# A change to a kernel

A Trainium2 kernel in Tile for eight cores. Each change is traced through the code before it is run; then its result is given, and at the end why.

## The inputs

From the reference program:

~~~python
kernel_name = 'mk_prb_d2_jaxref_r8_179cee'
~~~

The reference program's inputs, by name, type and shape, before any split over the cores:

~~~text
L0_attn_x: bfloat16 [4, 1024, 128]
L0_attn_w_kv_down: bfloat16 [128, 128]
L0_attn_w_kv_up: bfloat16 [128, 2048]
L0_attn_w_q: bfloat16 [128, 1024]
L0_attn_w_out: bfloat16 [1024, 128]
L0_ffn_w_gate: bfloat16 [352, 128]
L0_ffn_w_up: bfloat16 [352, 128]
L0_ffn_w_down: bfloat16 [128, 352]
L1_attn_wq: bfloat16 [128, 128]
L1_attn_bq: bfloat16 [128]
L1_attn_wk: bfloat16 [128, 128]
L1_attn_bk: bfloat16 [128]
L1_attn_wv: bfloat16 [128, 128]
L1_attn_bv: bfloat16 [128]
L1_attn_wo: bfloat16 [128, 128]
L1_attn_bo: bfloat16 [128]
L1_attn_rel_bias: bfloat16 [32, 16]
L1_ffn_W1: bfloat16 [512, 128]
L1_ffn_b1: bfloat16 [512]
L1_ffn_W2: bfloat16 [128, 512]
L1_ffn_b2: bfloat16 [128]
~~~

## The kernel

This version passes the check below. Parts that the changes do not touch are left out, as marked.

~~~python
import numpy as np
from concourse import bass, mybir
from concourse.libnrt import (
    PhysicalAddress,
    get_dma_mask_from_physical,
    logical_to_physical_core_id,
    TRN2_NUM_CORES_PER_NODE as NODE,
)
AF = mybir.ActivationFunctionType
ALU = mybir.AluOpType
AX = mybir.AxisListType
F32, F32R, F16, BF, U32, I32 = (mybir.dt.float32, mybir.dt.float32r, mybir.dt.float16, mybir.dt.bfloat16, mybir.dt.uint32, mybir.dt.int32)
GROUPS = [list(range(8))]
NEG = -1.0e30
S8 = float(np.sqrt(8.0))
EXPMASK = 0x7F800000
SHIFT = 25.0
RC_HI, RC_LO = 1e27, 1e-35
def input_shard_spec():
    b = ("core_a", "core_b")
    return {
        "L0_attn_x": (b, None, None),
        "L0_attn_w_q": (None, "hbm"),
        "L0_attn_w_out": ("hbm", None),
        "L0_ffn_w_gate": ("hbm", None),
        "L0_ffn_w_up": ("hbm", None),
        "L0_ffn_w_down": (None, "hbm"),
    }
def _phys(arm, rank):
    base = arm.logical - arm.logical % 8
    return logical_to_physical_core_id((base + rank) % NODE, arm.node_id_4, trn_type="TRN2")
def _route(arm, dst_rank):
    pd = _phys(arm, dst_rank)
    return dict(
        dma_engine_mask=get_dma_mask_from_physical(arm.pa.phys % NODE, pd),
        pid=PhysicalAddress.from_phys(pd).pnc,
        routing_id=arm.pa.rid,
    )
def _n_engines(arm, src, dst):
    return bin(get_dma_mask_from_physical(_phys(arm, src), _phys(arm, dst))).count("1")
def _buckets():
    r = np.arange(-127, 257)
    n = r
    nf = np.maximum(n, 1).astype(np.float32)
    large = 16 + (np.log(nf / np.float32(16)) / np.float32(np.log(8.0)) * np.float32(16)).astype(np.int32)
    large = np.minimum(large, 31)
    return np.maximum(np.where(n < 16, n, large), 0)
def kernel(tc, ins, outs):
    nc = tc.nc
    out = outs[0]
    mm = nc.tensor.matmul
    V, A, G = nc.vector, nc.scalar, nc.gpsimd
    import ml_dtypes
    eye = np.eye(128)
    kk, qq = np.meshgrid(np.arange(128), np.arange(128), indexing="ij")
# ... lines 56 to 96 left out
    with ExitStack() as es:
        cp = es.enter_context(tc.sbuf_pool(name="cp", bufs=1))
        wk2 = es.enter_context(tc.sbuf_pool(name="wk2", bufs=2))
        dr = es.enter_context(tc.tile_pool(name="dr", bufs=1, space=bass.MemoryType.DRAM))
        def T(shape, dt, name, tag=None):
            return cp.tile(shape, dt, name=name, tag=tag or name)
        wt = T([128, 512], BF, "wt")
# ... lines 104 to 149 left out
        flip = T([128, 2, 128], F16, "flip")
# ... lines 151 to 169 left out
        with nc.allow_non_contiguous_dma(reason="bias columns"):
# ... lines 171 to 188 left out
        def l1_zeros():
            for t in (twq, twk, qLt, kLt, qRt, kRt, *mpad):
                G.memset(t[:], 0.0)
            nc.sync.dma_start(out=qLt[0:5].rearrange("r a b c -> r (a b c)"), in_=c_qL[:, :])
            nc.sync.dma_start(out=kLt[0:5].rearrange("r a b c -> r (a b c)"), in_=c_kL[:, :])
            nc.sync.dma_start(out=qRt[0:5], in_=c_qR[bass.ds(h_s * 5, 5), :])
            nc.sync.dma_start(out=kRt[0:5], in_=c_kR[:, :])
        def l1_ones():
            G.memset(v1[:], 0.0)
            G.memset(v1[:, :, :, 8:9], 1.0)
        def ln_mv(src, n, nm):
            st = T([128, n, 6], F32, nm + "st")
            mv = T([128, n, 2], F32, nm + "mv")
            for t in range(n):
                V.bn_stats(out=st[:, t, :], in_=src(t))
                V.bn_aggr(out=mv[:, t, :], in_=st[:, t, :])
            return mv
        def ln_eps(mv, n, nm):
            v = T([128, n], F32, nm + "v")
            V.tensor_scalar(out=v[:], in0=mv[:, :, 1], scalar1=1e-5, scalar2=None, op0=ALU.add)
            return v
        def ln_rs(mv, n, nm):
            r = T([128, n], F32, nm + "r")
            G.tensor_tensor(out=r[:], in0=ln_eps(mv, n, nm)[:], in1=mhalf[:, 0:n], op=ALU.pow)
            return r
        def quant(x3, P, nb, out3, nm):
            bc = lambda ap: ap.unsqueeze(2).to_broadcast([P, nb, 16])
            sc = T([P, nb], F32, nm + "sc")
            y = wk2.tile([P, nb, 16], F32, tag="qy", name=nm + "y")
            def scale():
                am = T([P, nb], F32, nm + "am")
                V.tensor_reduce(out=am[:], in_=x3, axis=AX.X, op=ALU.max, apply_absolute_value=True)
                V.tensor_scalar(out=sc[:], in0=am[:], scalar1=float(np.float32(1.0 / 6.0)), scalar2=1e-12, op0=ALU.mult, op1=ALU.max)
                rc = T([P, nb], F32, nm + "rc")
                V.tensor_scalar(out=rc[:], in0=sc[:], scalar1=1.0 + 2.0**-22, scalar2=None, op0=ALU.mult)
                V.reciprocal(rc[:], rc[:])
                G.tensor_tensor(out=y[:], in0=x3, in1=bc(rc[:]), op=ALU.mult)
            def round_():
                K = wk2.tile([P, nb, 16], F32, tag="qK", name=nm + "K")
                V.tensor_scalar(out=K[:].bitcast(U32), in0=y[:].bitcast(U32), scalar1=EXPMASK, scalar2=None, op0=ALU.bitwise_and)
                V.tensor_scalar(out=K[:], in0=K[:], scalar1=1.0, scalar2=1.5 * 2.0**22, op0=ALU.max, op1=ALU.mult)
                V.tensor_tensor(out=y[:], in0=y[:], in1=K[:], op=ALU.add)
                V.tensor_tensor(out=y[:], in0=y[:], in1=K[:], op=ALU.subtract)
                G.tensor_tensor(out=out3, in0=y[:], in1=bc(sc[:]), op=ALU.mult)
            return scale, round_
        blk = lambda i: slice(128 * i, 128 * i + 128)
        def warm(o):
            n = o.shape[-1]
            mm(o, wt[:, 0:128], wt[:, 0:n], start=True, stop=True)
        with tc.collective(replica_groups=GROUPS, shared_outs=[rx[:], gat[:]], sems=6) as cc:
            l0 = ExitStack()
            order = lambda: tc.manual_schedule(engines={mybir.EngineType.PE, mybir.EngineType.DVE, mybir.EngineType.Activation})
            ps0 = l0.enter_context(tc.psum_pool(name="ps0", bufs=2))
            pp0 = l0.enter_context(tc.sbuf_pool(name="pp0", bufs=5))
            def big(name):
                return ps0.tile([128, 1024], F32, tag="st", bufs=3, name=name)
            def small(name, dt=F32, tag="m"):
                return ps0.tile([128, 512 if dt in (F32, F32R) else 1024], dt, tag=tag, bufs=1, name=name)
            xn = T([128, 8, 128], F32, "xn", "x32")
            xn16 = T([128, 8, 128], F16, "xn16", "x16")
            xnT = T([128, 1024], F16, "xnT", "xT")
            latT = T([128, 1024], F16, "latT")
            qT = T([128, 4, 1024], F16, "qT", "qT")
            kT = T([128, 4, 1024], F16, "kT", "kT")
# ... lines 253 to 255 left out
            rcs = T([128, 8, 8], F32, "rcs")
            half = lambda n: slice(512 * n, 512 * n + 512)
            toks = lambda t, n: slice(128 * t, 128 * (t + n))
            def norm0(ts, mv, r):
                for i, t in enumerate(ts):
                    last = V.tensor_scalar(out=xn16[:, t, :], in0=xb[:, t, :], scalar1=mv[:, i, 0:1], scalar2=r[:, i : i + 1], op0=ALU.subtract, op1=ALU.mult)
                return last
            def norm32(ts, mv, r):
                for i, t in enumerate(ts):
                    G.tensor_scalar(out=xn[:, t, :], in0=xb[:, t, :], scalar1=mv[:, i, 0:1], scalar2=r[:, i : i + 1], op0=ALU.subtract, op1=ALU.mult)
            def copy(eng, out, in_):
                (V.tensor_copy if eng is V else A.copy)(out=out, in_=in_)
            def front_t(t0, n):
                pt = small("pxT", F16)
                for i in range(n):
                    nc.tensor.transpose(pt[:, blk(i)], xn16[:, t0 + i, :], id16[:])
                A.copy(out=xnT[:, toks(t0, n)], in_=pt[:, 0 : 128 * n])
            def front_l(t0, n, eng, pre=0):
                p = small("plat", tag="m" if n == 4 else "po")
                for _ in range(pre):
                    warm(p[:, 0:512])
                mm(p[:, 0 : 128 * n], wkvd[:], xnT[:, toks(t0, n)], start=True, stop=True)
                copy(eng, latT[:, toks(t0, n)], p[:, 0 : 128 * n])
            def front_qk(dst, wsb, src, t0, n, c0, eng, scale=None):
                w = 128 if n == 1 else 512
                m = 512 // w if n == 1 else 2
                p = big("pqk")
                for d in range(m):
                    mm(p[:, w * d : w * d + 128 * n], wsb[:, blk(c0 + d)], src[:, toks(t0, n)], start=True, stop=True)
                o, i = dst[:, c0 : c0 + m, toks(t0, n)], p[:, 0 : w * m].rearrange("p (c n) -> p c n", c=m)[:, :, 0 : 128 * n]
                if scale:
                    A.mul(o, i, scale)
                else:
                    copy(eng, o, i)
            front_q = lambda t0, n, c0: front_qk(qT, wq0, xnT, t0, n, c0, A, 0.125)
            front_k = lambda t0, n, c0, eng: front_qk(kT, wkv[:, 0], latT, t0, n, c0, eng)
            def front_v(t, eng):
                p = big("pv")
                for d in range(2):
                    mm(p[:, half(d)], latT[:, blk(t + d)], wkv[:, 1, :], start=True, stop=True)
                copy(eng, v0[:, t : t + 2, :, 0:64], p[:].rearrange("p (t h d) -> p t h d", t=2, h=8))
            def rows(par):
                return slice(64 * par, 64 * par + 64)
            def normalise(j, po, k, hs):
                n = po.shape[1]
                V.reciprocal(rcs[:, j, k : k + n], po[:, :, 64])
                V.tensor_tensor(out=o16s[j][:].rearrange("p a b d -> p (a b) d")[:, hs, :], in0=po[:, :, 0:64], in1=rcs[:, j, k : k + n].unsqueeze(2).to_broadcast([128, n, 64]), op=ALU.mult)
            o16s = {}
            def true_banks(j, par):
                hs = [2 * c + par for c in range(4)]
                off = [(h, i) for h in hs for i in range(j)]
                return [[(h, j) for h in hs]] + [off[4 * b : 4 * b + 4] for b in range(len(off) // 4)]
            def true_max(j):
                mp = wk2.tile([128, 8, 8], F32, tag="mp", name="mp")
# ... lines 310 to 327 left out
            def true_scores(j, mt, par):
                pus = {}
                for b in range(j + 1):
# ... lines 331 to 338 left out
                    pu = wk2.tile([128, 512], BF, tag="put", name="put")
# ... lines 340 to 343 left out
            def true_values(j, par, pus, tag):
                if par == 0:
                    o16s[j] = wk2.tile([128, 2, 4, 64], F16, tag="o16", name="o16")
                po = big("po") if tag == "big" else small("po", tag=tag)
                po3 = po[:, 0:260].rearrange("p (h d) -> p h d", h=4)
                for c in range(4):
                    h = 2 * c + par
                    for i in range(j + 1):
                        mm(po3[:, c, :], pus[(h, i)], v0[:, i, h, :], start=(i == 0), stop=(i == j))
                normalise(j, po3, 4 * par, slice(par, 8, 2))
            def transpose_o(j, cs=range(4), tag="m"):
                p = small("poT", F16, tag=tag)
                for c in cs:
                    nc.tensor.transpose(p[:, blk(c)], o16s[j][:, c // 2, 2 * (c % 2) : 2 * (c % 2) + 2, :].rearrange("p a b -> p (a b)") , id16[:])
                sl = slice(128 * cs[0], 128 * cs[-1] + 128)
                V.tensor_copy(oT[:, j, sl], p[:, sl])
            mbig = T([128, 15, 128], BF, "mbig")
            def mask_table():
                G.memset(mbig[:, 0:7, :], 0.0)
                G.tensor_copy(mbig[:, 7, :], mskN)
                G.memset(mbig[:, 8:15, :], NEG)
            def true_pair(j, c):
                qf = wk2.tile([128, 128], F16, tag="qf", bufs=1, name="qf")
                V.tensor_copy(qf[:], qT[:, bass.ds(c, 1), bass.ds(128 * j, 128)].rearrange("p a b -> p (a b)"))
                kf = pp0.tile([128, 1024], F16, tag="pu", name="kf")
# ... lines 369 to 371 left out
                for par in range(2):
# ... lines 373 to 376 left out
                    nm = wk2.tile([128, 1], F32, tag="nmf", name="nmf")
                    V.tensor_reduce(out=nm[:], in_=tl[:], axis=AX.X, op=ALU.max, negate=True)
                    pu = pp0.tile([128, 1024], BF, tag="pu", name="puf")
# ... lines 380 to 383 left out
                    puT = pp0.tile([128, 1024], BF, tag="pu", name="putf")
# ... lines 385 to 387 left out
                rcf = wk2.tile([128, 2], F32, tag="rcf", name="rcf")
                V.reciprocal(rcf[:], po3[:, :, 64])
                of = wk2.tile([128, 2, 64], F16, tag="of", name="of")
# ... lines 391 to 394 left out
            def true_finish(j):
                pf = small("pff")
                for c in range(4):
                    mm(pf[:, 0:128], oT[:, bass.ds(j, 1), blk(c)].rearrange("p a b -> p (a b)"), wo0[:, c, :], start=(c == 0), stop=False)
                for a in range(2):
                    mm(pf[:, 0:128], hqT[:, a, bass.ds(128 * j, 128)], wdT[:, a, :], start=False, stop=(a == 1))
                V.tensor_copy(tx[:, bass.ds(j, 1), :].rearrange("p a b -> p (a b)"), pf[:, 0:128])
            pend = []
            pos = {}
            def unit(j, c):
# ... lines 405 to 418 left out
                pu = pp0.tile([128, 2, w], BF, tag="pu", name="pu")
# ... lines 420 to 423 left out
            def drain(n=0):
                while len(pend) > n:
                    j, c, pu = pend.pop(0)
                    if c == 0:
                        o16s[j] = wk2.tile([128, 2, 4, 64], F16, tag="o16", name="o16")
# ... lines 429 to 439 left out
            late = []
            def attend(*todo):
                for j, c, *work in todo:
                    unit(j, c)
                    drain(1)
                    for w in work:
                        w()
                    if late and late[0] < j and c:
                        transpose_o(late.pop(0))
            def residual(sl):
                n = sl.stop - sl.start
                o = bass.ds(h_g * 4 + sl.start, n) if sl.start < 4 else bass.ds(sl.start - h_g * 4, n)
                G.tensor_tensor(out=xs[:, o, :], in0=xb[:, sl, :], in1=tx[:, sl, :], op=ALU.add)
            def finish_mm(pf, j, cs, ffn, first, last):
                todo = [(hqT[:, a, blk(j)], wdT[:, a, :]) for a in range(2) if ffn] + [(oT[:, j, blk(c)], wo0[:, c, :]) for c in cs]
                for n, (l, r) in enumerate(todo):
                    mm(pf, l, r, start=(first and n == 0), stop=(last and n == len(todo) - 1))
            def finish_out(pf, js):
                sl = slice(js[0], js[-1] + 1)
                V.tensor_copy(tx[:, sl, :], pf[:, 0 : 128 * len(js)].rearrange("p (a b) -> p a b", b=128))
                if js[-1] < 7:
                    residual(sl)
            def finish0(*js):
                pf = small("pf")
                for n, j in enumerate(js):
                    finish_mm(pf[:, blk(n)], j, range(4), True, True, True)
                finish_out(pf, js)
# ... lines 467 to 474 left out
            def ffn_wgt():
                p = small("pwg", F32R)
                for a in range(4):
                    nc.tensor.transpose(p[:, 88 * a : 88 * a + 88], wguq[:, a, :], id32r[0:88, 0:88])
                V.tensor_copy(wguT[:], p[:, 0:352])
            def ffn_wdt():
                p = small("pwd", F16)
                for a in range(2):
                    nc.tensor.transpose(p[0:88, blk(a)], wdq[:, 88 * a : 88 * a + 88], id16[:])
                V.tensor_copy(wdT[:], p[0:88, 0:256].rearrange("p (a b) -> p a b", a=2))
            hqT = T([88, 2, 1024], F16, "hqT")
            fx = {}
            def ffn_x(n):
                xq = fx["xq", n] = wk2.tile([128, 4, 128], F32R, tag="xq", bufs=1, name="xq")
                fx["qx", n] = quant(xn[:, 4 * n : 4 * n + 4, :].rearrange("p a (n s) -> p (a n) s", s=16), 128, 32, xq[:].rearrange("p a (n s) -> p (a n) s", s=16), f"qx{n}")
                fx["qx", n][0]()
            def ffn_xt(n):
                xqT = fx["xqT", n] = wk2.tile([128, 512], F32R, tag="xqT", bufs=1, name="xqT")
                p = small("pxq", F32R)
                for t in range(4):
                    nc.tensor.transpose(p[:, blk(t)], fx["xq", n][:, t, :], id32r[:])
                V.tensor_copy(xqT[:], p[:])
                fx["hid", n] = wk2.tile([128, 4, 176], F32, tag="hid", bufs=1, name="hid")
            def ffn_gu(n, t):
                xqT, hid = fx["xqT", n], fx["hid", n]
                p = big("pgu")
                p3 = p[:].rearrange("p (t n) -> p t n", t=2)
                for d in range(2):
                    mm(p3[:, d, 0:352], xqT[:, blk(t + d)], wguT[:], start=True, stop=True)
                th = wk2.tile([128, 2, 176], F32, tag="th", name="th")
                A.activation(th[:], p3[:, :, 0:176], AF.Tanh, scale=0.5)
                sg = wk2.tile([128, 2, 176], F32, tag="sg", name="sg")
                V.scalar_tensor_tensor(out=sg[:], in0=th[:], scalar=1.0, in1=p3[:, :, 0:176], op0=ALU.add, op1=ALU.mult)
                V.scalar_tensor_tensor(out=hid[:, t : t + 2, :], in0=sg[:], scalar=0.5, in1=p3[:, :, 176:352], op0=ALU.mult, op1=ALU.mult)
            def ffn_h(n):
                hq = fx["hq", n] = wk2.tile([128, 4, 176], F16, tag="hq", bufs=1, name="hq")
                fx["qh", n] = quant(fx["hid", n][:].rearrange("p a (n s) -> p (a n) s", s=16), 128, 44, hq[:].rearrange("p a (n s) -> p (a n) s", s=16), f"qh{n}")
                fx["qh", n][0]()
            def ffn_ht(n):
                p = small("phq", F16)
                for a in range(2):
                    for t in range(4):
                        nc.tensor.transpose(p[0:88, blk(4 * a + t)], fx["hq", n][:, t, 88 * a : 88 * a + 88], id16[:])
                V.tensor_copy(hqT[:, :, 512 * n : 512 * n + 512], p[0:88, :].rearrange("p (a n) -> p a n", a=2))
            wl1 = {}
            def l1_weights():
                p = small("pwl", BF)
                for n, nm in enumerate(("wq", "wk", "wv", "wo")):
                    nc.tensor.transpose(p[:, blk(n)], wl1raw[nm][:], idbf)
                p4 = lambda n: p[:, blk(n)].rearrange("p (g i d) -> p g i d", g=4, i=4)
                V.tensor_copy(twq[:, :, :, 0:8], p4(0))
                V.tensor_copy(twk[:, :, :, 0:8], p4(1))
                tvo = T([128, 2, 128], BF, "tvo")
                V.tensor_copy(tvo[:].rearrange("p a b -> p (a b)"), p[:, 256:512])
                wl1["wv"], wl1["wo"] = tvo[:, 0, :], tvo[:, 1, :]
            tab = T([128, 2, 16, 2, 128], F16, "tab")
            tabx = T([128, 2, 16, 128], F16, "tabx")
            def l1_tables():
# ... lines 533 to 536 left out
                vd = dr.tile([16, 384], F16, name="vd")
# ... lines 538 to 551 left out
            def l1_subdiag():
                for a in range(2):
                    V.tensor_scalar(out=tabx[:, a], in0=tab[:, a, :, 1, :], scalar1=hfl[:, 0:1], scalar2=None, op0=ALU.mult)
            def ternary(w, nm):
                a = T([128, 4, 128], BF, nm + "a")
                s1 = T([128, 1], F32, nm + "s1")
                def asum():
                    V.tensor_reduce(out=s1[:], in_=w[:].rearrange("p a b -> p (a b)"), axis=AX.X, op=ALU.add, apply_absolute_value=True)
                def codes():
                    p = small("pt" + nm)
                    mm(p[:, 0:1], ones32[:], s1[:], start=True, stop=True)
                    th = T([128, 2], F32, nm + "th")
                    V.tensor_scalar(out=th[:, 0:1], in0=p[:, 0:1], scalar1=1.0 / 65536.0, scalar2=1e-8, op0=ALU.mult, op1=ALU.max)
                    V.tensor_scalar(out=th[:, 0:1], in0=th[:, 0:1], scalar1=0.5, scalar2=None, op0=ALU.mult)
                    V.tensor_scalar(out=th[:, 1:2], in0=th[:, 0:1], scalar1=-1.0, scalar2=None, op0=ALU.mult)
                    V.tensor_scalar(out=a[:], in0=w[:], scalar1=th[:, 0:1], scalar2=None, op0=ALU.is_gt)
                    V.scalar_tensor_tensor(out=a[:], in0=w[:], scalar=th[:, 1:2], in1=a[:], op0=ALU.is_lt, op1=ALU.subtract)
                def turn():
                    p = alloc[0]("pu" + nm, BF)
                    for c in range(4):
                        nc.tensor.transpose(p[:, blk(c)], a[:, c, :], idbf)
                    wts[nm] = T([128, 4, 128], BF, nm + "t")
                    V.tensor_scalar(out=wts[nm][:].rearrange("p a b -> p (a b)"), in0=p[:, 0:512], scalar1=-1.0, scalar2=None, op0=ALU.mult)
# ... lines 575 to 582 left out
            def l1_consts():
                p = alloc[0]("pcr")
                mm(p[0:1, 0:128], bvc[:], wl1["wo"], start=True, stop=True)
                crow = wts["crow"] = T([1, 128], F32R, "crow")
                V.tensor_tensor(out=crow[:], in0=p[0:1, 0:128], in1=bob2[:, 0, :], op=ALU.add)
                V.tensor_tensor(out=crow[:], in0=crow[:], in1=bob2[:, 1, :], op=ALU.add)
            nb = T([128, 8], F32, "nb")
            run = lambda f, *a: (lambda: f(*a))
            def first_tile():
                pus = [true_scores(0, mt0, par) for par in range(2)]
                true_values(0, 0, pus[0], "big")
                true_values(0, 1, pus[1], "m")
                late.append(0)
            with tc.manual_schedule(engines={mybir.EngineType.PE, mybir.EngineType.Activation, mybir.EngineType.DVE, mybir.EngineType.Pool}):
# ... lines 597 to 622 left out
                mt0 = wk2.tile([128, 128], F16, tag="mt", name="mt")
# ... lines 624 to 636 left out
            with tc.issue_after(last.ins), tc.manual_schedule(engines={mybir.EngineType.PE, mybir.EngineType.Activation, mybir.EngineType.Pool}):
                attend(
# ... lines 639 to 648 left out
                    (3, 2, run(front_v, 6, V), q_wdn[1]),
                    (3, 3, l1_tables, lambda: fx["qx", 0][1]()),
                    (4, 0, l1_weights, run(ffn_x, 1)),
                    (4, 1, mask_table),
                    (4, 2, run(ffn_xt, 0), lambda: fx["qx", 1][1]()),
                    (4, 3, run(ffn_gu, 0, 0)),
                    (5, 0, run(ffn_gu, 0, 2), tern1[0]),
# ... lines 656 to 658 left out
                    (6, 0, run(ffn_gu, 1, 2), tern1[1]),
                    (6, 1, lambda: fx["qh", 0][1]()),
                    (6, 2, run(ffn_h, 1), tern1[2]),
                    (6, 3, run(ffn_ht, 0), tern2[0]),
                    (7, 0, run(finish0, 0, 1, 2, 3), lambda: fx["qh", 1][1]()),
                    (7, 1),
                    (7, 2, tern2[1]),
# ... lines 666 to 671 left out
                pf = big("pf")
                for n, j in enumerate((4, 5, 6)):
                    finish_mm(pf[:, blk(n)], j, range(4), True, True, True)
                pf7 = big("pf7")
                finish_mm(pf7[:, 0:128], 7, (0, 1), True, True, False)
                transpose_o(7, (2, 3))
                bad = T([128, 1], F32, "bad")
# ... lines 679 to 684 left out
                V.tensor_copy(nbad[:], p[0:1, 0:1])
                finish_mm(pf7[:, 0:128], 7, (2, 3), False, False, True)
                finish_out(pf7, (7,))
            w1t = wts["w1"]
            rv = nc.values_load(nbad[0:1, 0:1], min_val=0, max_val=256)
            with tc.If(rv > 0):
                with tc.For_i(1, 8, 1) as j:
                    with tc.For_i(0, 4, 1) as c:
                        true_pair(j, c)
                    true_finish(j)
                residual(slice(0, 4))
                residual(slice(4, 7))
            for arm in tc.SwitchCoreId([mybir.EngineType.Pool], n=4 * NODE):
                d = 4 * ((arm.logical % 8) ^ 1) % 8
                for n in range(2):
                    o = d if n == 0 else 4 - d
                    cc.remote_dma(rx[:, 4 * n : 4 * n + 4, :], tx[:, o : o + 4, :], remote_sem=cc.sems[5 * n], **_route(arm, (arm.logical % 8) ^ 1))
            residual(slice(7, 8))
            for n in range(2):
                cc.wait_inc(cc.sems[5 * n], 16, acquire=[rx[:, 4 * n : 4 * n + 4, :]])
            l0.close()
            ps1 = es.enter_context(tc.psum_pool(name="ps1", bufs=1, reuse_waits="tile"))
            pp1 = es.enter_context(tc.sbuf_pool(name="pp1", bufs=22))
            def big1(name="d", dt=F32):
                return ps1.tile([128, 1024 if dt == F32 else 2048], dt, tag="d", bufs=2, name=name)
            er = ps1.tile([128, 2, 512], F32, tag="e", bufs=1, name="er")
            turn = [0]
            def misc(name, dt=F32):
                return ps1.tile([128, 512 if dt == F32 else 1024], dt, tag="m", bufs=1, name=name)
            x1 = T([128, 8, 128], F32, "x1", "x32")
            x1p = T([128, 4, 128], F32, "x1p", "latT")
            xm16 = T([128, 8, 128], F16, "xm16", "x16")
            xmT = T([128, 1024], F16, "xmT", "xT")
            q1 = T([128, 2, 4, 512], F16, "q1", "qT")
            k1 = T([128, 4, 1024], F16, "k1", "kT")
            g1 = T([128, 4, 512], BF, "g1")
            qaug = {}
            def ln1_stats(n, ts):
                if n not in mv1:
                    mv1[n] = T([128, 4, 2], F32, f"ln1mv{n}")
                for t in ts:
                    st = T([128, 6], F32, f"ln1st{n}{t}")
                    V.bn_stats(out=st[:], in_=x1[:, 4 * n + t, :])
                    V.bn_aggr(out=mv1[n][:, t, :], in_=st[:])
            def ln1_sqrt(n):
                sd1[n] = T([128, 4], F32, f"sd{n}")
                A.activation(sd1[n][:], mv1[n][:, :, 1], AF.Sqrt, bias=epst[:, 0:1])
            def ln1_norm(n):
                r = T([128, 4], F32, f"rsd{n}")
                V.reciprocal(r[:], sd1[n][:])
                for i in range(4):
                    t = 4 * n + i
                    last = V.tensor_scalar(out=xm16[:, t, :], in0=x1[:, t, :], scalar1=mv1[n][:, i, 0:1], scalar2=r[:, i : i + 1], op0=ALU.subtract, op1=ALU.mult)
                return last
            mv1, sd1 = {}, {}
            def turn1(n):
                pt = misc("pxmT", F16)
                for i in range(4):
                    nc.tensor.transpose(pt[:, blk(i)], xm16[:, 4 * n + i, :], id16[:])
                for i in range(2):
                    A.copy(out=xmT[:, 512 * n + 256 * i : 512 * n + 256 * i + 256], in_=pt[:, 256 * i : 256 * i + 256])
            def const_q(g, p):
                mm(p[:, 0:512], qLt[:, g].rearrange("p a b -> p (a b)"), qRt[:], start=True, stop=False)
            def const_k(g, n, p):
                s = slice(512 * n, 512 * n + 512)
                mm(p[:, 0:512], kLt[:, g].rearrange("p a b -> p (a b)"), kRt[:, s], start=True, stop=False)
            def proj_q0(p):
                mm(p[:, 0:512], twq[:, 0].rearrange("p a b -> p (a b)"), xmT[:, 0:512], start=False, stop=True)
                split = [lambda v=v: A.activation(q1[:, v, 0, :], p[:, 0:512], AF.Copy, scale=vmask[:, v : v + 1]) for v in range(2)]
                split[0]()
                return split[1]
            def proj_q(g):
                p = misc("pq1")
                const_q(g, p)
                mm(p[:, 0:512], twq[:, g].rearrange("p a b -> p (a b)"), xmT[:, 0:512], start=False, stop=True)
                qf = wk2.tile([128, 512], F16, tag="qf1", name="qf1")
                A.mul(qf[:], p[:, 0:512], 1.0 / S8)
                for v in range(2):
                    for u in range(2):
                        r = rw(2 * u + v)
                        G.tensor_copy(q1[r, v, g, :], qf[r, :])
            def proj_k(g, n, where=None, ready=False):
                p = where or misc("pk1")
                s = slice(512 * n, 512 * n + 512)
                if not ready:
                    const_k(g, n, p)
                mm(p[:, 0:512], twk[:, g].rearrange("p a b -> p (a b)"), xmT[:, s], start=False, stop=True)
                A.copy(out=k1[:, g, s], in_=p[:, 0:512])
            def ffn1(c):
                p = ps1.tile([128, 512], F32, tag="o", bufs=1, name="ph1")
                mm(p[:], w1t[:, c, :], xmT[:, 0:512], start=True, stop=True)
                A.activation(g1[:, c, :], p[:], AF.Gelu, bias=b1f[:, c : c + 1])
            def values1(n):
                p = misc("pv1")
                for t in range(4):
                    mm(p[:, blk(t)], xmT[:, blk(4 * n + t)], wl1["wv"], start=(t == 0), stop=(t == 3))
                A.copy(out=v1[:, 4 * n : 4 * n + 4, :, 0:8], in_=p[:, 0:512].rearrange("p (t h d) -> p t h d", t=4, h=16))
            def rw(i):
                return slice(32 * i, 32 * i + 32)
            def rw2(u):
                return slice(64 * u, 64 * u + 64)
            def sub(t, r, x, h):
                return tab[r, x, h, 1, :] if t else tabx[r, x, h, :]
            steps = [(tp, g) for tp in range(2) for g in range(4)]
            dlist = [(s_, v, n, tt) for s_ in range(8) for v in range(2) for n in range(2) for tt in range(2)]
            alist = [(s_, kk, v) for s_ in range(8) for v in range(2) for kk in range(4)]
            mps, pts, po1, o16s1 = {}, {}, {}, {}
            def maxes(d, pre=0):
                s_, v, n, tt = d
                tp, g = steps[s_]
                t = 2 * tp + tt
                if (v, n, tt) == (0, 0, 0):
                    mps[s_] = wk2.tile([128, 2, 4, 2], F32, tag="mp1", name="mp1")
                tl = big1()
                bd = {t: "d", (t - 1) % 8: "s"}
                hit = [k for k in bd if k // 4 == n]
                def scores():
                    for _ in range(pre):
                        warm(tl[:, 0:512])
                    for u in range(2):
                        mm(tl[:, 512 * u : 512 * u + 512], q1[rw2(u), v, g, blk(t)], k1[rw2(u), g, 512 * n : 512 * n + 512], start=True, stop=(not hit))
                def band():
                    for m, k in enumerate(hit):
                        for x in range(2):
                            for u in range(2):
                                h = 4 * g + 2 * u + v
                                r = rw2(u)
                                tb = tab[r, x, h, 0, :] if bd[k] == "d" else sub(t, r, x, h)
                                c = 64 * (x == u)
                                o = 512 * u + 128 * (k % 4) + c
                                mm(tl[:, o : o + 64], tb, flip[r, x, c : c + 64], start=False, stop=(x == 1 and m == len(hit) - 1))
                    V.tensor_reduce(out=mps[s_][:, tt, v::2, n], in_=tl[:].rearrange("p (u k) -> p u k", u=2), axis=AX.X, op=ALU.max)
                return scores, band
            def augment_max(s_, v):
                V.tensor_reduce(out=mpad[s_ % 2][:, v, :, v::2, 8], in_=mps[s_][:, :, v::2, :], axis=AX.X, op=ALU.max, negate=True)
            def augment(s_, v):
                tp, g = steps[s_]
                p = misc("pma")
                mm(p[:, 0:256], id16[:], q1[:, v, g, 256 * tp : 256 * tp + 256], start=True, stop=False)
                for tt in range(2):
                    mm(p[:, blk(tt)], mpad[s_ % 2][:, v, tt].rearrange("p a b -> p (a b)"), id16[:], start=False, stop=(tt == 1))
                qa = qaug[s_, v] = wk2.tile([128, 256], F16, tag="qa", bufs=4, name="qa")
                copy(V if (s_, v) == (7, 1) else A, qa[:], p[:, 0:256])
            def exps(a, pre=0):
                s_, kk, v = a
                tp, g = steps[s_]
                t0 = 2 * tp
                qa = qaug[s_, v]
                def half(k):
                    h0 = turn[0]
                    turn[0] = 256 - h0
                    todo = []
                    if k == t0:
                        todo.append((0, 256, lambda r, x, h: tab[r, x, h].rearrange("p a b -> p (a b)")))
                    elif k == t0 + 1:
                        todo.append((128, 256, lambda r, x, h: tab[r, x, h, 0, :]))
                    elif k == (t0 - 1) % 8:
                        todo.append((0, 128, lambda r, x, h: sub(t0, r, x, h)))
                    def scores():
                        for _ in range(pre):
                            warm(er[:, 0, h0 : h0 + 256])
                        for u in range(2):
                            mm(er[:, u, h0 : h0 + 256], k1[rw2(u), g, blk(k)], qa[rw2(u), :], start=True, stop=(not todo))
                    def band():
                        for n, (a0, a1, f) in enumerate(todo):
                            for x in range(2):
                                for u in range(2):
                                    r = rw2(u)
                                    mm(er[:, u, h0 + a0 : h0 + a1], flip[r, x, :], f(r, x, 4 * g + 2 * u + v), start=False, stop=(x == 1 and n == len(todo) - 1))
                        pu = pp1.tile([128, 512], BF, tag="pu1", name="pu1")
                        A.activation(pu[:].rearrange("p (u q) -> p u q", u=2), er[:, :, h0 : h0 + 256], AF.Exp)
                        for u in range(2):
                            pts[s_, 2 * u + v, k] = pu[:, 256 * u : 256 * u + 256]
                    return scores, band
                return [lambda k=k: half(k) for k in (2 * kk, 2 * kk + 1)]
            def values(s_, kk, heads=range(4)):
                g = steps[s_][1]
                if s_ % 2 == 0 and kk == 0 and s_ // 2 not in po1:
                    po1[s_ // 2] = ps1.tile([128, 512], F32, tag="o", bufs=1, name="po1")
                o = po1[s_ // 2][:, 256 * (s_ % 2) : 256 * (s_ % 2) + 256]
                for e in range(2):
                    k = 2 * kk + e
                    for i in heads:
                        mm(o[rw(i), :], v1[:, k, 4 * g + i, :], pts.pop((s_, i, k)), start=(k == 0), stop=(k == 7), tile_position=(0, 32 * i))
            oTs = {}
            def out_a(s_):
                o = po1[s_ // 2][:, 256 * (s_ % 2) : 256 * (s_ % 2) + 256]
                oTs[s_] = wk2.tile([128, 256], BF, tag="oTs", name="oTs")
                copy(V if s_ == 6 else A, oTs[s_][:], o)
            def out_b(s_):
                tp, g = steps[s_]
                if g == 0:
                    o16s1[tp] = wk2.tile([128, 2, 16, 8], F16, tag="o161", name="o161")
                p = misc("poT1", BF)
                for tt in range(2):
                    nc.tensor.transpose(p[:, blk(tt)], oTs[s_][:, tt::2], idbf)
                yield
                p4 = p[:, 0:256].rearrange("p (t i d) -> p t i d", t=2, i=4)
                rc = wk2.tile([128, 2, 4], F32, tag="rc1", name="rc1")
                V.reciprocal(rc[:], p4[:, :, :, 8])
                V.tensor_tensor(out=o16s1[tp][:, :, 4 * g : 4 * g + 4, :], in0=p4[:, :, :, 0:8], in1=rc[:].unsqueeze(3).to_broadcast([128, 2, 4, 8]), op=ALU.mult)
                yield
            ys = {}
            def fin1(tp, pf=None):
# ... lines 889 to 892 left out
                oT1 = wk2.tile([128, 256], F16, tag="oT1", name="oT1")
# ... lines 894 to 898 left out
                for tt in range(2):
                    mm(pf[:, blk(tt)], oT1[:, blk(tt)], wl1["wo"], start=False, stop=(tt == 1))
                yield
                ys[tp] = T([128, 256], BF, f"y{tp}")
                V.tensor_tensor(out=ys[tp][:], in0=pf[:, 0:256], in1=x1p[:, 2 * tp : 2 * tp + 2, :].rearrange("p a b -> p (a b)"), op=ALU.add)
                yield
            def fin_ffn(tp, pf, tts=range(2)):
                for tt in tts:
                    for c in range(4):
                        mm(pf[:, blk(tt)], g1[:, c, 256 * tp + tt : 256 * tp + 256 : 2], wts["w2"][:, c, :], start=(tt + c == 0), stop=False)
                    mm(pf[:, blk(tt)], ones32r[:], wts["crow"][:], start=False, stop=False)
            def send(tp, y):
                for arm in tc.SwitchCoreId([mybir.EngineType.Pool], n=4 * NODE):
                    rank = arm.logical % 8
                    cc.remote_dma(gat[:, rank, 2 * tp : 2 * tp + 2, :], y[:].rearrange("p (a b) -> p a b", a=2), remote_sem=cc.sems[1 + tp], **_route(arm, 0))
                    if rank == 0:
                        cc.wait_inc(cc.sems[1 + tp], sum(_n_engines(arm, r, 0) for r in range(8)), acquire=[gat[:]])
                for n in range(2):
                    (nc.sync, nc.scalar if tp else nc.sync)[n].dma_start(
                        out=out[:, :, :].rearrange("b (h t p n) c -> p (b h) t (n c)", h=2, p=128, n=2)[:, 4 * n : 4 * n + 4, tp, :],
                        in_=gat[:, 4 * n : 4 * n + 4, 2 * tp : 2 * tp + 2, :].rearrange("p r n c -> p r (n c)"),
                    )
            LEAD = 7
            with tc.manual_schedule(engines={mybir.EngineType.PE, mybir.EngineType.Activation}):
                expt1 = T([128, 1], F32, "expt1")
                A.activation(expt1[:], bad[:], AF.Sqrt)
                w = big1("warm")
                pq, pk = er[:, 0, :], er[:, 1, :]
                for n in range(10):
                    warm(w[:, 0:512])
                const_q(0, pq)
                const_k(0, 0, pk)
                with tc.manual_schedule(engines={mybir.EngineType.DVE, mybir.EngineType.Pool}):
                    add = lambda E, a, b: E.tensor_tensor(out=x1[:, a:b, :], in0=xs[:, a:b, :], in1=rx[:, a:b, :], op=ALU.add)
                    add(V, 0, 2)
                    add(G, 2, 4)
                    add(G, 4, 6)
                    add(G, 6, 8)
                    ln1_stats(0, range(4))
                    ln1_sqrt(0)
                    ln1_stats(1, range(2))
                    ln1_norm(0)
                    ln1_stats(1, range(2, 4))
# ... lines 942 to 949 left out
                with tc.issue_after(last.ins):
                    for _ in range(2):
                        warm(w[:, 0:512])
                    more_q = proj_q0(pq)
                    proj_k(0, 0, pk, True)
                    for _ in range(3):
                        warm(w[:, 0:512])
                    turn1(1)
                    more_q()
                    def after_max(d):
                        if d % 4 == 3:
                            augment_max(d // 8, (d // 4) % 2)
                    def gelu_table():
                        A.activation(expt1[:], sd1[1][:, 0:1], AF.Gelu)
# ... lines 964 to 969 left out
                    for d in range(LEAD):
                        sc, bn = maxes(dlist[d])
                        sc()
                        bn()
                        after_max(d)
                        if d == 5:
                            augment(0, 0)
                        for f in fill.get(d, ()):
                            f()
                    slots = {n: [] for n in range(72)}
                    put = lambda n, f, *a: slots[n].append(lambda: f(*a))
                    alloc[0] = misc
                    put(3, values1, 0)
# ... lines 983 to 991 left out
                    for s_ in range(7):
                        for kk in range(4):
                            put(8 * s_ + 6 + (2 - s_ // 6) * kk, values, s_, kk)
                        put(8 * s_ + (12 if s_ < 6 else 10), out_a, s_)
                        ob = out_b(s_)
                        put(8 * s_ + (16 if s_ < 6 else 11), next, ob)
                        put(8 * s_ + (17 if s_ < 6 else 12), next, ob)
                    fin, pfs = [], []
                    put(60, lambda: pfs.append(big1("pf1")))
                    put(60, lambda: fin_ffn(1, pfs[0], (0,)))
                    put(61, lambda: fin_ffn(1, pfs[0], (1,)))
                    put(43, lambda: fin.append(fin1(0)))
                    for n in (43, 44, 45):
                        put(n, lambda: next(fin[0]))
                    for kk in range(4):
                        put(58 + kk, values, 7, kk, (0, 2))
                        put(62 + kk - kk // 3, values, 7, kk, (1, 3))
                    for n in range(len(slots)):
                        work = []
                        d = n + LEAD
                        if n < len(alist):
                            work.extend(exps(alist[n], 1 if n > 58 else 0))
                        if d < len(dlist):
                            work.insert(1, lambda: maxes(dlist[d]))
                        for f in work:
                            sc, bn = f()
                            sc()
                            bn()
                        if d < len(dlist):
                            after_max(d)
                        for f in slots[n]:
                            f()
                    out_a(7)
                    for _ in out_b(7):
                        pass
                    for _ in fin1(1, pfs[0]):
                        pass
            for tp in range(2):
                send(tp, ys[tp])
~~~

## The check

Each version is built for the chip and then run in the instruction-level simulator with its race detector on. The run must end, and the outputs must be finite and agree with the reference within bounds. A version can fail by a data race, a semaphore race, a deadlock, NaN or inf, wrong values, a read of memory that it has not written, or a refusal by the build. The simulator fills memory that was never written with NaN and refuses most reads of bytes that still belong to an earlier tile. Tile gives a tile its slot at its first write; tiles of one tag take their slots in the order in which the code first writes them, while other ready work may be reordered; a deadlock over slots is found when the kernel is built.

## Change 1, to the kernel above

~~~diff
--- before.py
+++ after.py
@@ -234,7 +234,7 @@
         blk = lambda i: slice(128 * i, 128 * i + 128)
         def warm(o):
             n = o.shape[-1]
-            mm(o, wt[:, 0:128], wt[:, 0:n], start=True, stop=True)
+            return mm(o, wt[:, 0:128], wt[:, 0:n], start=True, stop=True)
         with tc.collective(replica_groups=GROUPS, shared_outs=[rx[:], gat[:]], sems=6) as cc:
             l0 = ExitStack()
             order = lambda: tc.manual_schedule(engines={mybir.EngineType.PE, mybir.EngineType.DVE, mybir.EngineType.Activation})
@@ -709,6 +709,12 @@
                 return ps1.tile([128, 1024 if dt == F32 else 2048], dt, tag="d", bufs=2, name=name)
             er = ps1.tile([128, 2, 512], F32, tag="e", bufs=1, name="er")
             turn = [0]
+            done = []
+            def free(m):
+                if done:
+                    tc.declare_no_dep(m.ins, done[-1], reason="other half of the banks")
+                if len(done) > 1:
+                    tc.add_manual_dep(m.ins, done[-2].name, mybir.DependencyInfo(mybir.DependencyClass.Sync, mybir.DependencyReason.DATA), reason="half free")
             def misc(name, dt=F32):
                 return ps1.tile([128, 512 if dt == F32 else 1024], dt, tag="m", bufs=1, name=name)
             x1 = T([128, 8, 128], F32, "x1", "x32")
@@ -842,17 +848,18 @@
                         todo.append((0, 128, lambda r, x, h: sub(t0, r, x, h)))
                     def scores():
                         for _ in range(pre):
-                            warm(er[:, 0, h0 : h0 + 256])
+                            free(warm(er[:, 0, h0 : h0 + 256]))
                         for u in range(2):
-                            mm(er[:, u, h0 : h0 + 256], k1[rw2(u), g, blk(k)], qa[rw2(u), :], start=True, stop=(not todo))
+                            free(mm(er[:, u, h0 : h0 + 256], k1[rw2(u), g, blk(k)], qa[rw2(u), :], start=True, stop=(not todo)))
                     def band():
                         for n, (a0, a1, f) in enumerate(todo):
                             for x in range(2):
                                 for u in range(2):
                                     r = rw2(u)
-                                    mm(er[:, u, h0 + a0 : h0 + a1], flip[r, x, :], f(r, x, 4 * g + 2 * u + v), start=False, stop=(x == 1 and n == len(todo) - 1))
+                                    free(mm(er[:, u, h0 + a0 : h0 + a1], flip[r, x, :], f(r, x, 4 * g + 2 * u + v), start=False, stop=(x == 1 and n == len(todo) - 1)))
                         pu = pp1.tile([128, 512], BF, tag="pu1", name="pu1")
-                        A.activation(pu[:].rearrange("p (u q) -> p u q", u=2), er[:, :, h0 : h0 + 256], AF.Exp)
+                        ex = A.activation(pu[:].rearrange("p (u q) -> p u q", u=2), er[:, :, h0 : h0 + 256], AF.Exp)
+                        done.append(ex.ins)
                         for u in range(2):
                             pts[s_, 2 * u + v, k] = pu[:, 256 * u : 256 * u + 256]
                     return scores, band
~~~

### Trace

1. The hunks in order.
 - `warm` now returns its matmul; `o`, `wt` and the flags are unchanged.
 - A list `done` and a helper `free(m)` are new. `free` drops the dependency of `m.ins` on `done[-1]` and adds a Sync edge to `done[-2]`.
 - In `exps`, the warm, score and band matmuls into `er` go through `free`. The Exp is kept as `ex`, and `ex.ins` is appended to `done`.
 - `er` is `[128, 2, 512]` F32, tag "e", bufs 1. No shape, tag, slot count or index changes.

2. `warm` returning a value. Its older callers, such as `warm(w[:, 0:512])`, ignore the result. `m.ins` is used as `last.ins` already is in `tc.issue_after(last.ins)`, so an instruction handle carries that attribute. The line closes.

3. Banks of `er`. Per partition it is 2 × 512 × 4 = 4096 bytes, so two PSUM banks of 2048 bytes. Index `u` picks the bank: u=0 is the first, u=1 the second. `h0` picks columns 0..255 or 256..511 inside each bank. The halves therefore split both banks by columns. Both halves lie in the same two banks, and each score matmul writes 128 output partitions, that is all four quadrants.

4. First trips. `turn[0]` starts at 0.
 - Half 0 of `alist[0]`: kk=0, k=0, h0=0, `turn[0]` becomes 256. `done` is empty, so `free` does nothing. Earlier readers of `er`, from `more_q` and `proj_k(0, 0, pk, True)`, stay under the tracker. Exp e0 reads `er[:, :, 0:256]`, and `done` = [e0].
 - Half 1: k=1, h0=256. `done[-1]` is e0, so its edge is dropped; `len(done) > 1` is false, so no edge is added. The matmuls write `er[:, u, 256:512]`. e1 is appended.
 - Half 2: h0=0. `done[-1]` = e1 is dropped and `done[-2]` = e0 is waited for; e0 read columns 0..255, the same columns.
 - Middle, half 64: h0=0, dropped e63, kept e62. Last, half 127: h0=256, dropped e126, kept e125.
 The alternation is right: does a matmul ever overwrite columns whose Exp has not read them? No, because `done[-2]` is always the last reader of that half, and the band matmuls run before the next append.

5. Is the direction of the manual edge right? `add_manual_dep(m.ins, done[-2].name, ...)` puts the later instruction first and the earlier one second, and the earlier one exists when the call is made. It matches an edge held by the waiting instruction, towards what it waits for. Sync class is the right one across PE and Activation. No cycle follows: e(i-2) depends on matmuls of half i-2 only, which precede half i on the PE queue.

6. Accumulate bits. A score matmul with `start=True` on columns 256..511 clears the bits of its whole bank, including the columns of the other half. Does that break an open group there? The loop calls `sc()` and then `bn()` for one half before the next half's `sc()`, so the earlier group has had its stop. The Trainium skill's PSUM page says the clear touches bits and not data, and matmuls complete in program order. Data awaiting the Exp stays intact. This suspicion is closed.

7. The two row tiles. For u=0 the operands start at partition 0 and write bank 0; for u=1 they start at partition 64 and write bank 1. Band matmuls keep the same pairing through `r = rw2(u)` and `er[:, u, ...]`. Different row tiles never write one bank here.

8. The dropped edge. During half 1, TensorE writes `er[:, 0, 256:512]`, and e0 reads `er[:, :, 0:256]`. Those are different bytes, as the reason string says, but the same banks and the same quadrants. The Trainium skill's PSUM page says a TensorE write and a ScalarE read of one bank × quadrant raise a collision at disjoint columns too, and that readers mostly get wrong data. So the dropped edge guarded something real. Is there another order between e0 and half 1's matmuls?

9. Candidates for that order.
 - `qa`: `qa = qaug[s_, v]` was copied before both halves of one `alist` entry. Half 1 uses the same `qa` as half 0, so that wait says nothing about e0.
 - `k1`: written by ACT in `proj_k`; within a steady step nothing is rewritten between the halves.
 - `maxes`: `work.insert(1, lambda: maxes(dlist[d]))` puts two matmuls and possibly band ones between the halves. They write `tl` from `big1()`, tag "d", two slots, freed by the DVE reduce. That wait is on DVE, and `mps` does not depend on Exp. It delays PE but orders nothing against e0. For n ≥ 57, `d = n + 7` is ≥ 64, so even this gap is gone.
 - `values`: reads `pts`, hence waits on Exps. For s_=0, kk=0 it sits in slot 6 and reads k=0 and 1 of both v, which come from `alist[0]` and `alist[1]`. It never reads the Exp just issued in the same entry, and it lies after both halves.
 - `pu`: tag "pu1", 22 buffers, written by ACT, so it constrains ACT against PE and not PE against the newest Exp.
 Inside one `alist` entry the first half's Exp is thus unordered with the second half's score matmul.

10. Middle and last trips. For n=32 the two halves use k=0 and 1 of s_=4, e64 against the matmuls of half 65, again with only `maxes` between. For n=63, half 127's warm call writes `er[:, 0, 256:512]` right after half 126's scores and band on PE; e126 has to wait for those matmuls and then read both banks, so PE and ACT overlap directly. PE does not stop for e126, since its new wait is on e125 only.

11. Other places. Does dropping an edge hide an Exp's own dependency on its matmuls? `declare_no_dep` is called on `m.ins` towards an earlier Exp, so the edges from a later Exp to its matmuls remain. No tile is added, so space and slots do not change. How the builder treats `declare_no_dep` in detail is not shown; taken as its name says, the edge goes.

12. Weighing. Column bookkeeping, edge direction and accumulate bits hold. The same-bank overlap of PE writes and the Exp read is left with no order, and it is met at half 1 and in nearly every later entry. On a chip, a run where it never overlaps would need timing luck, most unlikely at slots 57 to 63. Values could be untouched in a byte-level model, but the expected first failure is a bank conflict reported by the race detector on `er`, between an Exp and the next half's matmul.

Verdict before the run: it fails with a data race (chance of passing: 8 in 100).

### Result

The version failed with a data race.

~~~text
concourse.bass_interp.WorkerRaceCondition: Worker process crashed during simulation: 5 (exit code 1), 6 (exit code 1), 7 (exit code 1), 8 (exit code 1)
Worker 5 raised bass_rust.PsumBankConflict: PSUM bank conflict (core 4): Activation READ(er_2854) and the earlier PE WRITE(er_2854) both use PSUM bank 0, partitions 0-31, and nothing orders them: the earlier instruction is PE instruction #2024 and engine Activation is only synchronized with PE instructions through #2014. Two engines may not access one 2048-byte PSUM bank within the same 32-partition quadrant at the same time, reads included and whether or not their bytes overlap (here partitions 0-127 on PE and 0-127 on Activation): the bank is one single-ported RAM per partition and the hardw [cut]
Prior Instruction I-3077 :  PE Matmult out=[dt.float32@er_2854_set+384:[[1024, 128], [1, 128]]] in=[dt.float16@tab_221_set:[[8192, 64], [1, 128]], dt.float16@flip_150_set:[[256, 64], [1, 128]]] start_tensor_calc=False stop_tensor_calc=False tile_size=(64, 128) tile_position=(0, 0) ldweights=False  layer=timed_kernel
Current Instruction I-3070 : ACT Activation wait:S[PE_88]>=1066 out=[dt.bfloat16@pu1_3069_set:[[512, 128], [1, 512]]] in=[dt.float32@er_2854_set:[[1024, 128], [512, 2], [1, 256]], 0, 1, 0] func=ActivationFunctionType.Exp  update:S[Activation_88]++1 layer=timed_kernel
Prior Instruction Traceback:
File "kernel.py", line 1026, in kernel
bn()
File "kernel.py", line 859, in band
free(mm(er[:, u, h0 + a0 : h0 + a1], flip[r, x, :], f(r, x, 4 * g + 2 * u + v), start=False, stop=(x == 1 and n == l
~~~

## Trying a fix

Steps 8 and 9 found it: I-3070 is e0, reading columns 0..255 of both banks; I-3077, offset 384 = 256 + 128, is half 1's band write in bank 0. Alternate units need separate banks. Splitting by u gives each bank one row tile and adds no PSUM.

~~~diff
--- before.py
+++ after.py
@@ -837,32 +837,31 @@
                 t0 = 2 * tp
                 qa = qaug[s_, v]
-                def half(k):
-                    h0 = turn[0]
-                    turn[0] = 256 - h0
+                def half(u):
+                    r = rw2(u)
                     todo = []
-                    if k == t0:
-                        todo.append((0, 256, lambda r, x, h: tab[r, x, h].rearrange("p a b -> p (a b)")))
-                    elif k == t0 + 1:
-                        todo.append((128, 256, lambda r, x, h: tab[r, x, h, 0, :]))
-                    elif k == (t0 - 1) % 8:
-                        todo.append((0, 128, lambda r, x, h: sub(t0, r, x, h)))
+                    for e in range(2):
+                        k, c = 2 * kk + e, 256 * e
+                        if k == t0:
+                            todo.append((c, c + 256, lambda r, x, h: tab[r, x, h].rearrange("p a b -> p (a b)")))
+                        elif k == t0 + 1:
+                            todo.append((c + 128, c + 256, lambda r, x, h: tab[r, x, h, 0, :]))
+                        elif k == (t0 - 1) % 8:
+                            todo.append((c, c + 128, lambda r, x, h: sub(t0, r, x, h)))
                     def scores():
                         for _ in range(pre):
-                            free(warm(er[:, 0, h0 : h0 + 256]))
-                        for u in range(2):
-                            free(mm(er[:, u, h0 : h0 + 256], k1[rw2(u), g, blk(k)], qa[rw2(u), :], start=True, stop=(not todo)))
+                            free(warm(er[:, u, 0:256]))
+                        for e in range(2):
+                            free(mm(er[:, u, 256 * e : 256 * e + 256], k1[r, g, blk(2 * kk + e)], qa[r, :], start=(e == 0), stop=(e == 1 and not todo)))
                     def band():
                         for n, (a0, a1, f) in enumerate(todo):
                             for x in range(2):
-                                for u in range(2):
-                                    r = rw2(u)
-                                    free(mm(er[:, u, h0 + a0 : h0 + a1], flip[r, x, :], f(r, x, 4 * g + 2 * u + v), start=False, stop=(x == 1 and n == len(todo) - 1)))
+                                free(mm(er[:, u, a0:a1], flip[r, x, :], f(r, x, 4 * g + 2 * u + v), start=False, stop=(x == 1 and n == len(todo) - 1)))
                         pu = pp1.tile([128, 512], BF, tag="pu1", name="pu1")
-                        ex = A.activation(pu[:].rearrange("p (u q) -> p u q", u=2), er[:, :, h0 : h0 + 256], AF.Exp)
+                        ex = A.activation(pu[:], er[:, u, :], AF.Exp)
                         done.append(ex.ins)
-                        for u in range(2):
-                            pts[s_, 2 * u + v, k] = pu[:, 256 * u : 256 * u + 256]
+                        for e in range(2):
+                            pts[s_, 2 * u + v, 2 * kk + e] = pu[:, 256 * e : 256 * e + 256]
                     return scores, band
-                return [lambda k=k: half(k) for k in (2 * kk, 2 * kk + 1)]
+                return [lambda u=u: half(u) for u in range(2)]
             def values(s_, kk, heads=range(4)):
                 g = steps[s_][1]
~~~

Units alternate between banks 0 and 1, so done[-1] always read the other bank and done[-2] the bank being written. Exp count, width, buffers and pts keys stay. The new reliance is on start only at e == 0, whose bank-wide clear lets e == 1 overwrite, as values1 already does. The main risk is how the builder treats declare_no_dep where no edge may exist. Chance of passing: 85 in 100.

The patched version passed the check.

The run confirms that units alternating between banks pass with `free` left in, under the simulator only (the patched version was not run on a chip). The patch cures the fault and keeps the overlap; it gives up the column halves. "Alternate units need separate banks" holds only if the overlap is kept: restoring the order also cures. "gives each bank one row tile" leaves out `warm`, which uses 128 rows. `turn = [0]` has no printed use left.

## Why change 1 failed

The deciding rule is in the message and in the Trainium skill's PSUM page: two engines may not touch one bank × quadrant at once, whether or not the bytes overlap. In the passing kernel Tile's own same-bank tracking kept the edge to the newest Exp. Results on a chip would be at risk too, since the page measures that colliding readers mostly get wrong data (not run for this kernel).

The trace in hindsight. The forecast was right, by the real cause. Step 8 decided it, naming disjoint columns in the same banks; step 9 ruled out other orders.

Step 9 is false where it says k=0 and 1 of both v "come from `alist[0]` and `alist[1]`". The comprehension runs `for v in range(2) for kk in range(4)`, so for s_=0, kk=0 they come from entries 0 and 4; entry 1 is (0, 1, 0). Its conclusion stands: slot 6 comes after both.

Step 5 is false where it says that e(i-2) depends on matmuls of half i-2 "only". Once the 22 buffers of "pu1" are in use, an Exp also waits for the `values` matmuls that read the tile whose slot it takes over. Those matmuls come earlier on the PE queue, so its conclusion of no cycle stands.

Step 10 is false in a detail: it speaks of "half 126's scores and band on PE", but half 126 has s_=7, t0=2 and k=6, which meets no branch of `todo`, so its `bn()` issues only the Exp. The overlap it describes needs no band.

The result settles step 11's doubt: the edge does go. The reported writer is a band matmul of half 1, which step 8's "TensorE writes" covers.

To carry over. When a change drops a dependency between two engines because they touch different bytes of PSUM, check whether those bytes share a 2 KiB bank and quadrant. If so, the two accesses still need an order, reads included.
